# A change to a kernel

A Trainium2 kernel in raw Bass. Each change is traced through the code before it is run; then its result is given, and at the end why.

## The inputs

The reference program's inputs, by name, type and shape:

~~~text
x: float32 [1, 128, 512]
ctx_2048: float32 [1, 12544, 512]
L0_xattn_ln_w: float32 [512]
L0_xattn_ln_b: float32 [512]
L0_xattn_wq: float32 [2048, 512]
L0_xattn_wq_scale: float32 []
L0_xattn_q_in_scale: float32 [512]
L0_xattn_wqx: float32 [2048, 512]
L0_xattn_wqx_scale: float32 []
L0_xattn_qx_in_scale: float32 [512]
L0_xattn_wk: float32 [1024, 512]
L0_xattn_wk_scale: float32 []
L0_xattn_k_in_scale: float32 [512]
L0_xattn_wv: float32 [1024, 512]
L0_xattn_wv_scale: float32 []
L0_xattn_v_in_scale: float32 [512]
L0_xattn_w_kv_x: float32 [2048, 512]
L0_xattn_qln_w: float32 [128]
L0_xattn_qln_b: float32 [128]
L0_xattn_kln_w: float32 [128]
L0_xattn_kln_b: float32 [128]
L0_xattn_qxln_w: float32 [128]
L0_xattn_qxln_b: float32 [128]
L0_xattn_kxln_w: float32 [128]
L0_xattn_kxln_b: float32 [128]
L0_xattn_wproj: float32 [512, 4096]
L0_xattn_proj_w_scale: float32 []
L0_xattn_proj_in_scale: float32 []
L0_xattn_proj_smooth: float32 [4096]
L0_attn_ln_g: float32 [512]
L0_attn_ln_b: float32 [512]
L0_attn_Wq: float32 [512, 512]
L0_attn_bq: float32 [512]
L0_attn_Wk: float32 [512, 512]
L0_attn_bk: float32 [512]
L0_attn_Wv: float32 [512, 512]
L0_attn_bv: float32 [512]
L0_attn_Wo: float32 [512, 512]
L0_attn_bo: float32 [512]
L0_ffn_wg: float32 [32, 512]
L0_ffn_w1: float32 [32, 512, 192]
L0_ffn_v1: float32 [32, 512, 192]
L0_ffn_w2: float32 [32, 192, 512]
~~~

## The kernel

This version passes the check below. Parts that the changes do not touch are left out, as marked.

~~~python
from contextlib import ExitStack
import concourse.bass as bass
from concourse import mybir
ALU = mybir.AluOpType
ACT = mybir.ActivationFunctionType
AX = mybir.AxisListType.X
F32 = mybir.dt.float32
F16 = mybir.dt.float16
BF16 = mybir.dt.bfloat16
I32 = mybir.dt.int32
P = 128
T = 128
C = 512
NC = C // P
D = 128
NH = 16
G = 8
HPG = NH // G
S_CTX = 12544
TILES = 7
BLK = TILES * P
NBLK = S_CTX // BLK
HALF = BLK // 2
EPS = 1e-5
FP8_MAX = 448.0
W_UP = 256.0
V_UP = 16.0
Q_UP = 16.0
P_UP = 4096.0
UNITS = [(0, 1), (2, 3), (4, 5), (6,)]
TURNS = [(0, 4), (4, 7)]
SH = 16
SD = C // SH
E = 32
K_TOP = 8
F = 192
SLOTS = 8
BIG = 1e30
COLS = {}
# ... lines 40 to 46 left out
N_COLS = _at
SCALARS = ("wq", "wqx", "wk", "wv", "proj_w", "proj_in")
ROWS = 2 * C + len(SCALARS)
LN_AT = {"qx": 0, "k": NH, "q": NH + G}
N_LN = 2 * NH + G
PIECES = (1, 2, 3, 0)
LO_DVE = 3
def build(nc, x, ctxT, wqT, wqxT, wkT, wvT, wkvT, wprojT, cols_in, rows_in, Wq, Wk, Wv, Wo, wgT, w1v1, w2, out):
    with ExitStack() as ctx:
        named = {}
        def sem(name):
            if name not in named:
                named[name] = ctx.enter_context(nc.semaphore(name))
            return named[name]
# ... lines 61 to 64 left out
            def __init__(self, at):
                self.at = at
            def put(self, name, shape, dt):
                n = size[dt]
                for k in shape[1:]:
                    n *= k
                t = nc.alloc_sbuf_tensor_at(name, shape, dt, offset=self.at)
                self.at += (n + 31) // 32 * 32
                assert self.at <= limit, (name, self.at, limit)
                return t
# ... lines 75 to 78 left out
        rcp_in = small.put("rcp_in", [P, 4 * NC + 2 * NH], F32)
# ... lines 80 to 104 left out
        qx_affine = small.put("qx_affine", [P, 2], F32)
# ... lines 106 to 113 left out
        def expert_slot(place, k):
            return (place.put(f"w1v1_{k}", [P, NC, 2 * F], F32), place.put(f"w2a_{k}", [P, C], F32),
                    place.put(f"w2b_{k}", [P, C], F32))
# ... lines 117 to 126 left out
        cq_c = pb.put("cq_c", [P, NH, T], F32)
        cq_bf = Place(b0).put("cq_bf", [P, NH, T], BF16)
        cq_f = Place(b0 + NH * T * 4).put("cq_f", [P, NH, T], F32)
        pb = Place(b0 + NC * NH * D * 4)
        wkv_s = pb.put("wkv_s", [P, NC, 2 * G * D], F32)
# ... lines 132 to 137 left out
        coreq = pm.put("coreq", [P, NH, T], F32)
        w_hl = pm.put("w_hl", [P, 2, NC, G, 2 * D], F16)
        ctx_s = pm.put("ctx_s", [P, NC, BLK], F32)
        qx_hl = pm.put("qx_hl", [P, 2, NH, T], F16)
# ... lines 142 to 151 left out
        acc = pm.put("acc", [P, NH, D], F32)
# ... lines 153 to 161 left out
        qx_sb = pa.put("qx_sb", [P, NH, D], F32)
        k_sb = pa.put("k_sb", [P, G, D], F32)
        assert pa.at <= m_pr
        qx_full = y_f
# ... lines 166 to 195 left out
        SLOT_AFTER = ["context", "context", "proj", "proj", "proj", "proj", "proj", "proj"]
        ps = ctx.enter_context(nc.psum_tensor("ps", [P, 8, 512], F32))
        KV, TT, SS, OO = 0, 2, 5, 7
        def col(name, k=0):
            return cols[:, COLS[name][0] + k:COLS[name][0] + k + 1]
        def scalar(name):
            k = 2 * C + SCALARS.index(name)
            return rows[:, k:k + 1]
        def count(b, g, per_step, k):
            return b * (G * per_step) + (g * per_step + k)
        def on(b, g, k):
            return (b, g + k) if g + k < G else (b + 1, g + k - G)
        block = ctx.enter_context(nc.Block())
        @block.sync
        def _(sp):
# ... lines 211 to 218 left out
            sp.dma_start(wq_s[:, :, :], wqT.rearrange("(c p) n -> p c n", p=P)).then_inc(sem("wq_in"), 16)
            sp.wait_ge(sem("kproj_mm"), 2)
            sp.wait_ge(sem("vproj_mm"), 2)
            for half in range(2):
                n = slice(half * G * D, (half + 1) * G * D)
                sp.dma_start(wkv_s[:, :, n], wkvT.rearrange("(c p) n -> p c n", p=P)[:, :, n]).then_inc(sem(f"wkv_in{half}"), 16)
            sp.wait_ge(sem("coreq"), 1)
            sp.wait_ge(sem("wkv_lo_dve"), LO_DVE)
            sp.wait_ge(sem("wkv_lo_pool"), G - LO_DVE)
            sp.dma_start(wproj_s[:, :, :], wprojT.rearrange("(c p) n -> p c n", p=P)).then_inc(sem("wproj_in"), 16)
            with sp.Fori(0, NBLK - 1) as b:
                sp.wait_ge(sem("ctx_split"), b * TILES + TILES)
                sp.dma_start(ctx_s[:, :, :], ctx_view[:, :, bass.ds(b * BLK + BLK, BLK)]).then_inc(sem("ctx_in"), 16)
            def load_expert(slot, e):
                w13, wa, wb = slots[slot]
                s = sem(f"expert_in{slot}")
                sp.dma_start(w13[:, :, :], w1v1[e].rearrange("(c p) f -> p c f", p=P)).then_inc(s, 16)
                sp.dma_start(wa[:, :], w2[e][0:P, :]).then_inc(s, 16)
                sp.dma_start(wb[0:F - P, :], w2[e][P:F, :]).then_inc(s, 16)
# ... lines 238 to 240 left out
            load_expert(0, 0)
            sp.wait_ge(sem("o_done"), NBLK * NH + 1)
            sp.dma_start(wg_s[:, :, :], wgT.rearrange("(c p) n -> p c n", p=P)).then_inc(sem("wg_in"), 16)
            sp.wait_ge(sem("proj_mm"), 1)
# ... lines 245 to 259 left out
        def _(pe):
            def transposes(dst_bank, src, n, signal, group=4):
                for k in range(n):
                    mm = pe.transpose(ps[:, dst_bank + k // group, (k % group) * P:(k % group + 1) * P], src(k), ident[:, :])
                    if k % group == group - 1 or k == n - 1:
                        mm.then_inc(sem(signal), 1)
            def project(bank, xT, w, n_blocks, signal):
                for n in range(n_blocks):
                    for c in range(NC):
                        mm = pe.matmul(ps[:, bank + n, :], xT[:, c, :], w[:, c, n * 512:(n + 1) * 512],
                                       start=(c == 0), stop=(c == NC - 1))
                    mm.then_inc(sem(signal), 1)
            pe.wait_ge(sem("ident"), 1)
            pe.wait_ge(sem("xn2"), 1)
            transposes(0, lambda k: xn[:, k * P:(k + 1) * P], NC, "xnT_mm")
            pe.wait_ge(sem("xq"), 1)
            pe.wait_ge(sem("wqx_in"), 16)
            project(4, xq[:, NC:2 * NC, :], wqx_s, 4, "qxproj_mm")
            pe.wait_ge(sem("xq"), 2)
            pe.wait_ge(sem("wk_in"), 16)
            project(0, xq[:, 2 * NC:3 * NC, :], wk_s, 2, "kproj_mm")
            pe.wait_ge(sem("xq"), 3)
            pe.wait_ge(sem("wv_in"), 16)
            project(2, xq[:, 3 * NC:4 * NC, :], wv_s, 2, "vproj_mm")
            pe.wait_ge(sem("qx_hat"), 4)
            transposes(4, lambda k: qx_sb[:, k, :], NH, "qxhatT_mm")
            pe.wait_ge(sem("k_hat"), 2)
            transposes(0, lambda k: k_sb[:, k, :], G, "khatT_mm")
            pe.wait_ge(sem("xq"), 4)
            pe.wait_ge(sem("wq_in"), 16)
            pe.wait_ge(sem("qxhatT"), 4)
            project(4, xq[:, 0:NC, :], wq_s, 4, "qproj_mm")
            def own_q_turn():
                for n in range(4):
                    pe.wait_ge(sem("q_hat"), n + 1)
                    for k in range(4 * n, 4 * n + 4):
                        mm = pe.transpose(ps[:, 4 + n, (k % 4) * D:(k % 4 + 1) * D], q_sb[:, k, :], ident[:, :])
                    mm.then_inc(sem("qhatT_mm"), 1)
            def own_scores():
                pe.wait_ge(sem("khatT"), 2)
                for h in range(NH):
                    if h % 4 == 0:
                        pe.wait_ge(sem("qhatT"), h // 4 + 1)
                    mm = pe.matmul(ps[:, 4 + h // 4, (h % 4) * T:(h % 4 + 1) * T], qT[:, h, :],
                                   khatT[:, (h // HPG) * P:(h // HPG + 1) * P], start=True, stop=True)
                mm.then_inc(sem("own_scores_mm"), 1)
            def own_p_turn():
                for n in range(4):
                    pe.wait_ge(sem("own_probs"), 4 * n + 4)
                    for k in range(4 * n, 4 * n + 4):
                        mm = pe.transpose(ps[:, 4 + n, (k % 4) * T:(k % 4 + 1) * T], probs[:, k, :], ident[:, :])
                    mm.then_inc(sem("own_probsT_mm"), 1)
            def own_outputs():
                for h in range(NH):
                    if h % 4 == 0:
                        pe.wait_ge(sem("own_probsT"), h // 4 + 1)
                    if h == 0:
                        pe.wait_ge(sem("v_sb"), 2)
                    mm = pe.matmul(ps[:, 4 + h // 4, (h % 4) * D:(h % 4 + 1) * D], probsT[:, h, :],
                                   v_sb[:, (h // HPG) * D:(h // HPG + 1) * D], start=True, stop=True)
                    if h % 4 == 3:
                        mm.then_inc(sem("own_pv_mm"), 1)
            def own_o_turn():
                pe.wait_ge(sem("core"), 1)
                transposes(4, lambda k: q_sb[:, k, :], NH, "coreT_mm")
            def kv_unit(b, g, u, in_block=None):
                if g == 0:
                    pe.wait_ge(sem("ctx_split"), b * TILES + (UNITS[u][-1] + 1))
                first = isinstance(b, int) and b == 0 and g == 0 and u < 2
                if not first:
                    pe.wait_ge(sem("k_norm"), count(b, g, 4, u - 1))
                for i, t in enumerate(UNITS[u]):
                    o = ps[:, KV + u % 2, i * 2 * D:(i + 1) * 2 * D]
                    for c in range(NC):
                        for xp, wp in ((0, 0), (0, 1), (1, 0)):
                            mm = pe.matmul(o, ctx_hl[:, xp, c, t * P:(t + 1) * P], w_hl[:, wp, c, g, :],
                                           start=(c == 0 and xp + wp == 0), stop=(c == NC - 1 and xp == 1))
                mm.then_inc(sem("kv_mm"), 1)
            def k_turn(b, g, ring_full=True, banks=(TT + 1, TT + 2)):
                pe.wait_ge(sem("k_norm"), count(b, g, 4, 4))
                for j, (t0, t1) in enumerate(TURNS):
                    if j == 1 and ring_full:
                        pe.wait_ge(sem("p_lo"), count(b, g - 2, 4, 3))
                    for t in range(t0, t1):
                        mm = pe.transpose(ps[:, banks[j], (t - t0) * P:(t - t0 + 1) * P], kn[:, g % 2, t * P:(t + 1) * P], ident[:, :])
                    mm.then_inc(sem("k_turn_mm"), 1)
            def scores(b, g, h):
                head = g * HPG + h
                if h == 0:
                    pe.wait_ge(sem("k_lo"), count(b, g, 2, 2))
                else:
                    pe.wait_ge(sem("probs"), count(b, g, 2, 1))
                for qp, kp in ((0, 0), (0, 1), (1, 0)):
                    for half in range(2):
                        mm = pe.matmul(ps[:, SS + half, 0:HALF], qx_hl[:, qp, head, :],
                                       khT[:, g % 2, kp, half * HALF:(half + 1) * HALF],
                                       start=(qp + kp == 0), stop=(qp == 1), skip_group_check=True)
                mm.then_inc(sem("scores_mm"), 1)
# ... lines 358 to 368 left out
            def outputs(b, g, h):
                pe.wait_ge(sem("p_lo"), count(b, g, 4, 2 * h + 2))
                if h == 0:
                    pe.wait_ge(sem("v_lo"), count(b, g, 4, 4))
                pe.wait_ge(sem("o_done"), count(b, g, 2, h + 1))
                for t in range(TILES):
                    tile = slice(t * P, (t + 1) * P)
                    pe.matmul(ps[:, OO, 0:2 * D].rearrange("p (a d) -> p a d", a=2), prT[:, h, 0, tile], vhl[:, g % 4, :, tile],
                              start=(t == 0), stop=False)
                    mm = pe.matmul(ps[:, OO, 0:D], prT[:, h, 1, tile], vhl[:, g % 4, 0, tile], start=False, stop=(t == TILES - 1))
                mm.then_inc(sem("pv_mm"), 1)
            def x_turn(g):
                pe.wait_ge(sem("xout"), g + 1)
                if g < G - 1:
                    pe.wait_ge(sem("p_lo"), count(NBLK - 1, g + 1, 4, 2))
                for h in range(HPG):
                    mm = pe.transpose(ps[:, TT + 1, h * T:(h + 1) * T], acc[:, g * HPG + h, :], ident[:, :])
                mm.then_inc(sem("x_turn_mm"), 1)
# ... lines 387 to 399 left out
            def step(b, g, last):
                ahead = G - g if last else NBLK * G
                scores(b, g, 1)
                if last and g == G - 1:
                    pe.wait_ge(sem("x_taken"), G - 2)
                p_turn(b, g, 0, ahead > 1)
                if ahead > 2:
                    kv_unit(*on(b, g, 2), 1)
                    kv_unit(*on(b, g, 2), 2)
                if last and ahead <= 2:
                    out_project(3)
                if last and g:
                    x_turn(g - 1)
                if last and ahead <= 2:
                    out_project(3)
                p_turn(b, g, 1, ahead > 1)
                outputs(b, g, 0)
                if ahead > 2:
                    kv_unit(*on(b, g, 2), 3)
                if ahead > 1:
                    scores(*on(b, g, 1), 0)
                if last and ahead <= 3:
                    out_project(4 if ahead == 3 else 7)
                if ahead > 3:
                    kv_unit(*on(b, g, 3), 0)
                if ahead > 2:
                    if last and g:
                        pe.wait_ge(sem("x_taken"), g)
                    k_turn(b, g + 2)
                outputs(b, g, 1)
            pe.wait_ge(sem("khatT"), 2)
            pe.wait_ge(sem("wkv_lo_dve"), 1)
            kv_unit(0, 0, 0)
            kv_unit(0, 0, 1)
            own_q_turn()
            kv_unit(0, 0, 2)
            own_scores()
            kv_unit(0, 0, 3)
            pe.wait_ge(sem("wkv_lo_dve"), 2)
            kv_unit(0, 1, 0)
            pe.wait_ge(sem("v_sb"), 2)
            k_turn(0, 0, ring_full=False, banks=(TT + 1, TT))
            own_p_turn()
            kv_unit(0, 1, 1)
            own_outputs()
            kv_unit(0, 1, 2)
            own_o_turn()
            kv_unit(0, 1, 3)
            pe.wait_ge(sem("wkv_lo_dve"), 3)
            kv_unit(0, 2, 0)
            pe.wait_ge(sem("k_full"), 2)
            k_turn(0, 1, ring_full=False, banks=(TT + 1, TT))
            pe.wait_ge(sem("qx_lo"), 4)
            pe.wait_ge(sem("coreT"), NH)
            scores(0, 0, 0)
            pe.wait_ge(sem("k_full"), 4)
            pe.wait_ge(sem("wkv_lo_pool"), G - LO_DVE)
            with pe.Fori(0, NBLK - 1) as b:
                for g in range(G):
                    step(b, g, False)
            for g in range(G):
                step(NBLK - 1, g, True)
            out_project(2 * NH - HPG - projected[0])
# ... lines 463 to 465 left out
            pe.wait_ge(sem("a_xn"), 1)
            transposes(0, lambda k: a_xn[:, k * P:(k + 1) * P], NC, "a_xT_mm")
            pe.wait_ge(sem("a_xT"), NC)
            for k, (w, signal) in enumerate(((0, "a_QT_mm"), (1, "a_KT_mm"))):
# ... lines 470 to 510 left out
                def up(k):
                    pe.wait_ge(sem(f"expert_in{k}"), it * 48 + 48)
                    if k >= 2:
                        pe.wait_ge(sem("hid"), it * SLOTS + (k - 1))
                    for c in range(NC):
                        mm = pe.matmul(ps[:, 2 + k % 2, 0:2 * F], a_xT[:, c, :], slots[k][0][:, c, :],
                                       start=(c == 0), stop=(c == NC - 1))
                    mm.then_inc(sem("up_mm"), 1)
                def turn(k):
                    pe.wait_ge(sem("hid"), it * SLOTS + (k + 1))
                    if k >= 2:
                        pe.wait_ge(sem("hidT"), it * (2 * SLOTS) + (2 * k - 2))
                    pe.transpose(ps[:, 4 + k % 2, 0:T], hid[:, k % 2, 0:P], ident[:, :])
                    pe.transpose(ps[0:F - P, 4 + k % 2, T:2 * T], hid[:, k % 2, P:F], ident[:, :]).then_inc(sem("hid_turn_mm"), 1)
                def down(k):
                    pe.wait_ge(sem("hidT"), it * (2 * SLOTS) + (2 * k + 2))
                    pe.matmul(ps[:, 6, :], hidT[:, k % 2, 0, :], slots[k][1][:, :], start=(k == 0), stop=False)
                    pe.matmul(ps[:, 6, :], hidT[0:F - P, k % 2, 1, :], slots[k][2][0:F - P, :], start=False,
                              stop=(k == SLOTS - 1)).then_inc(sem("y_mm"), 1)
# ... lines 530 to 539 left out
        def _(act):
            def ctx_high(b, t):
                if t == 0:
                    act.wait_ge(sem("ctx_in"), b * 16 + 16)
                sl = slice(t * P, (t + 1) * P)
                act.activation(ctx_hl[:, 0, :, sl], ctx_s[:, :, sl], ACT.Copy).then_inc(sem("ctx_high"), 1)
            for n, piece in enumerate(PIECES):
                act.wait_ge(sem("y_f"), n + 1)
                for k in range(piece * NC, (piece + 1) * NC):
                    ins = act.activation(xq[:, k, :], y_f[:, k, :], ACT.Copy, scale=cols[:, k:k + 1])
                ins.then_inc(sem("xq"), 1)
            def normalise(tag, n, dst, bank):
                act.wait_ge(sem(f"own_{tag}_mul"), n + 1)
                for h in range(4):
                    k = LN_AT[tag] + 4 * n + h
                    ins = act.activation(dst[:, 4 * n + h, :], ps[:, bank + n, h * D:(h + 1) * D], ACT.Identity,
                                         bias=head_add[:, k:k + 1], scale=head_mul[:, k:k + 1])
                ins.then_inc(sem(f"{tag}_hat"), 1)
            for n in range(4):
                normalise("qx", n, qx_sb, 4)
            for n in range(2):
                normalise("k", n, k_sb, 0)
            for t in range(TILES):
                ctx_high(0, t)
            for n in range(2):
                act.wait_ge(sem("vproj_mm"), n + 1)
                act.activation(v_sb[:, n * 512:(n + 1) * 512], ps[:, 2 + n, :], ACT.Copy, scale=scalar("wv")).then_inc(sem("v_sb"), 1)
            act.wait_ge(sem("qx_affine"), 1)
            for n in range(4):
                act.wait_ge(sem("qxhatT_mm"), n + 1)
                src = ps[:, 4 + n, :].rearrange("p (a d) -> p a d", d=D)
                act.activation(qx_hl[:, 0, 4 * n:4 * n + 4, :], src, ACT.Identity, bias=qx_affine[:, 1:2], scale=qx_affine[:, 0:1])
                act.activation(qx_full[:, 4 * n:4 * n + 4, :], src, ACT.Identity, bias=qx_affine[:, 1:2], scale=qx_affine[:, 0:1])\
                   .then_inc(sem("qxhatT"), 1)
            for n in range(2):
                act.wait_ge(sem("khatT_mm"), n + 1)
                act.activation(khatT[:, n * 512:(n + 1) * 512], ps[:, n, :], ACT.Identity, bias=col("kln_b"),
                               scale=col("kln_w")).then_inc(sem("khatT"), 1)
            def wkv_high(g):
                if g % (G // 2) == 0:
                    act.wait_ge(sem(f"wkv_in{g // (G // 2)}"), 16)
                act.activation(w_hl[:, 0, :, g, :], wkv_s[:, :, g * 2 * D:(g + 1) * 2 * D], ACT.Copy, scale=W_UP)\
                   .then_inc(sem("wkv_hi"), 1)
            for n in range(4):
                if n < LO_DVE:
                    wkv_high(n)
                normalise("q", n, q_sb, 4)
            def own_turned(dst, n, signal, **affine):
                act.wait_ge(sem(f"{signal}_mm"), n + 1)
                act.activation(dst[:, 4 * n:4 * n + 4, :], ps[:, 4 + n, :].rearrange("p (a d) -> p a d", d=D),
                               ACT.Identity if affine else ACT.Copy, **affine).then_inc(sem(signal), 1)
            def v_high(b, g, u):
                act.wait_ge(sem("kv_mm"), count(b, g, 4, u + 1))
                n, t0 = len(UNITS[u]), UNITS[u][0]
                act.activation(vhl[:, g % 4, 0, t0 * P:(t0 + n) * P].rearrange("p (t d) -> p t d", d=D),
                               ps[:, KV + u % 2, 0:n * 2 * D].rearrange("p (t k d) -> p t k d", k=2, d=D)[:, :, 1, :], ACT.Copy,
                               scale=V_UP / W_UP).then_inc(sem("v_hi"), 1)
            def k_affine(b, g, first=False, banks=(TT + 1, TT + 2)):
                for j, (t0, t1) in enumerate(TURNS):
                    src = ps[:, banks[j], 0:(t1 - t0) * P]
                    act.wait_ge(sem("k_turn_mm"), count(b, g, 2, j + 1))
                    act.activation(khT[:, g % 2, 0, t0 * P:t1 * P], src, ACT.Identity, bias=col("kxln_b"),
                                   scale=col("kxln_w")).then_inc(sem("k_hi"), 1)
                    if not first:
                        act.wait_ge(sem("k_lo"), count(b, g, 2, j - 1))
                    act.activation(kfull[:, t0 * P:t1 * P], src, ACT.Identity, bias=col("kxln_b"),
                                   scale=col("kxln_w")).then_inc(sem("k_full"), 1)
            def exps(b, g, h):
                head = g * HPG + h
                act.wait_ge(sem("nm_new"), count(b, g, 2, h + 1))
                act.activation(pr[:, h, :].rearrange("p (a n) -> p a n", a=2), ps[:, SS:SS + 2, 0:HALF], ACT.Exp,
                               bias=nm_new[:, head:head + 1], scale=1.0 / Q_UP,
                               accum_out=rsum[:, head:head + 1]).then_inc(sem("probs"), 1)
                act.activation(alpha[:, head:head + 1], nm_old[:, head:head + 1], ACT.Exp, bias=nm_new[:, head:head + 1],
                               scale=-1.0).then_inc(sem("alpha"), 1)
            def p_high(b, g, h):
                for j, (t0, t1) in enumerate(TURNS):
                    act.wait_ge(sem("p_turn_mm"), count(b, g, 4, 2 * h + j + 1))
                    act.activation(prT[:, h, 0, t0 * P:t1 * P], ps[:, TT + (2 * h + j) % 3, 0:(t1 - t0) * P], ACT.Copy,
                                   scale=P_UP).then_inc(sem("p_hi"), 1)
            def step(b, g, last):
                ahead = G - g if last else NBLK * G
                split_on = g == G - 3 and not last
                def split(u):
                    if split_on:
                        act.wait_ge(sem("kv_mm"), count(b, G - 1, 4, u + 1))
                        for t in UNITS[u]:
                            ctx_high(b + 1, t)
                split(0)
                p_high(b, g, 0)
                exps(b, g, 1)
                if ahead > 2:
                    v_high(*on(b, g, 2), 1)
                    split(1)
                    v_high(*on(b, g, 2), 2)
                p_high(b, g, 1)
                split(2)
                if ahead > 2:
                    v_high(*on(b, g, 2), 3)
                split(3)
                if ahead > 1:
                    exps(*on(b, g, 1), 0)
                if ahead > 3:
                    v_high(*on(b, g, 3), 0)
                if ahead > 2:
                    k_affine(*on(b, g, 2))
            v_high(0, 0, 0)
            v_high(0, 0, 1)
            for n in range(4):
                own_turned(qT, n, "qhatT", bias=col("qln_b"), scale=col("qln_w"))
            v_high(0, 0, 2)
            v_high(0, 0, 3)
            wkv_high(3)
            act.wait_ge(sem("own_nmax"), 1)
            for h in range(NH):
                act.activation(probs[:, h, :], ps[:, 4 + h // 4, (h % 4) * T:(h % 4 + 1) * T], ACT.Exp, bias=nmx[:, h:h + 1],
                               scale=D ** -0.5, accum_out=den[:, h:h + 1]).then_inc(sem("own_probs"), 1)
            v_high(0, 1, 0)
            k_affine(0, 0, first=True, banks=(TT + 1, TT))
            for n in range(4):
                own_turned(probsT, n, "own_probsT")
            v_high(0, 1, 1)
            wkv_high(4)
            wkv_high(5)
            v_high(0, 1, 2)
            wkv_high(6)
            wkv_high(7)
            v_high(0, 1, 3)
            v_high(0, 2, 0)
            k_affine(0, 1, banks=(TT + 1, TT))
            exps(0, 0, 0)
            with act.Fori(0, NBLK - 1) as b:
                for g in range(G):
# ... lines 673 to 679 left out
            for n in range(4):
                act.wait_ge(sem("a_PT_mm"), n + 1)
                act.activation(a_PT[:, 4 * n:4 * n + 4, :], ps[:, n, :].rearrange("p (a d) -> p a d", d=T), ACT.Copy)\
                   .then_inc(sem("a_PT"), 1)
            act.wait_ge(sem("e_nmax"), 1)
# ... lines 685 to 692 left out
        def _(pool):
            links = [0]
            def link(ins):
                links[0] += 1
                ins.then_inc(sem("pool_link"), 1)
                pool.wait_ge(sem("pool_link"), links[0])
# ... lines 699 to 706 left out
            def rstds(tag, n):
                pool.wait_ge(sem(f"var_{tag}"), 1)
                link(pool.tensor_scalar(vare[:, 0:n], mv[:, 0:n, 1], EPS, 1.0, ALU.add, ALU.mult))
                pool.tensor_tensor(rstd[:, 0:n], vare[:, 0:n], neghalf[:, 0:n], ALU.pow).then_inc(sem(f"rstd_{tag}"), 1)
# ... lines 711 to 715 left out
            def normaliser(tag, n):
                at = LN_AT[tag] + 4 * n
                k = SCALARS.index("w" + tag)
                sl = slice(at, at + 4)
                pool.wait_ge(sem(f"own_{tag}_var"), n + 1)
                link(pool.tensor_scalar(head_var[:, sl], head_mv[:, sl, 1], wscale2[:, k:k + 1], EPS, ALU.mult, ALU.add))
                link(pool.tensor_tensor(head_rstd[:, sl], head_var[:, sl], neghalf[:, 0:4], ALU.pow))
                pool.tensor_scalar(head_mul[:, sl], head_rstd[:, sl], rows[:, 2 * C + k:2 * C + k + 1], None, ALU.mult)
                link(pool.tensor_scalar(head_neg[:, sl], head_rstd[:, sl], wscale_neg[:, k:k + 1], None, ALU.mult))
                pool.tensor_tensor(head_add[:, sl], head_mv[:, sl, 0], head_neg[:, sl], ALU.mult).then_inc(sem(f"own_{tag}_mul"), 1)
            def split_tile(b, t):
                sl = slice(t * P, (t + 1) * P)
                pool.wait_ge(sem("ctx_high"), b * TILES + (t + 1))
                pool.tensor_tensor(ctx_hl[:, 1, :, sl], ctx_s[:, :, sl], ctx_hl[:, 0, :, sl], ALU.subtract)\
                    .then_inc(sem("ctx_split"), 1)
            for n in range(4):
                normaliser("qx", n)
            for n in range(2):
                normaliser("k", n)
            for t in range(TILES):
                split_tile(0, t)
            for n in range(4):
                normaliser("q", n)
            def wkv_low(g):
                pool.wait_ge(sem("wkv_hi"), g + 1)
                link(pool.tensor_scalar(wkv_s[:, :, g * 2 * D:(g + 1) * 2 * D], wkv_s[:, :, g * 2 * D:(g + 1) * 2 * D], W_UP, None,
                                        ALU.mult))
                pool.tensor_tensor(w_hl[:, 1, :, g, :], wkv_s[:, :, g * 2 * D:(g + 1) * 2 * D], w_hl[:, 0, :, g, :], ALU.subtract)\
                    .then_inc(sem("wkv_lo_pool"), 1)
            def k_rstd(b, g, u):
                n = len(UNITS[u])
                pool.wait_ge(sem("k_var"), count(b, g, 4, u + 1))
                pool.tensor_tensor(kvar[:, u % 2, 0:n], kmv[:, u % 2, 0:n, 1], k_eps[:, 0:n], ALU.add)\
                    .then_inc(sem("k_vare"), 1)
                pool.wait_ge(sem("k_vare"), count(b, g, 4, u + 1))
                pool.tensor_tensor(krstd[:, u % 2, 0:n], kvar[:, u % 2, 0:n], neghalf[:, 0:n], ALU.pow).then_inc(sem("k_rstd"), 1)
            def k_low(b, g):
                for j, (t0, t1) in enumerate(TURNS):
                    sl = slice(t0 * P, t1 * P)
                    pool.wait_ge(sem("k_full"), count(b, g, 2, j + 1))
                    pool.tensor_tensor(khT[:, g % 2, 1, sl], kfull[:, sl], khT[:, g % 2, 0, sl], ALU.subtract)\
                        .then_inc(sem("k_lo"), 1)
            def step(b, g, last):
                ahead = G - g if last else NBLK * G
                def split(u):
                    if g == G - 3 and not last:
                        for t in UNITS[u]:
                            split_tile(b + 1, t)
                split(0)
                if ahead > 2:
                    for u in range(1, len(UNITS)):
                        k_rstd(*on(b, g, 2), u)
                        split(u)
                if ahead > 3:
                    k_rstd(*on(b, g, 3), 0)
                if ahead > 2:
                    k_low(*on(b, g, 2))
            for u in range(len(UNITS)):
                k_rstd(0, 0, u)
            k_low(0, 0)
            wkv_low(3)
            for u in range(len(UNITS)):
                k_rstd(0, 1, u)
                wkv_low(4 + u)
            k_rstd(0, 2, 0)
            k_low(0, 1)
            with pool.Fori(0, NBLK - 1) as b:
                for g in range(G):
                    step(b, g, False)
            for g in range(G):
# ... lines 786 to 789 left out
        def _(dve):
            links = [0]
            def link(ins):
                links[0] += 1
                ins.then_inc(sem("dve_link"), 1)
                dve.wait_ge(sem("dve_link"), links[0])
            def norm_row(tag, dst, src, signal=None):
                link(dve.bn_stats(stat[:, 0, :], src))
                dve.bn_aggr(mv[:, 0, :], stat[:, 0, :]).then_inc(sem(f"var_{tag}"), 1)
                dve.wait_ge(sem(f"var_{tag}"), 1)
                dve.wait_ge(sem(f"rstd_{tag}"), 1)
                ins = dve.tensor_scalar(dst, src, mv[:, 0, 0:1], rstd[:, 0:1], ALU.subtract, ALU.mult)
                if signal:
                    ins.then_inc(sem(signal), 1)
                else:
                    link(ins)
            def head_stats(tag, n, bank):
                dve.wait_ge(sem(f"{tag}proj_mm"), n + 1)
                for h in range(4):
                    ins = dve.bn_stats(head_stat[:, LN_AT[tag] + 4 * n + h, :], ps[:, bank + n, h * D:(h + 1) * D])
                link(ins)
                for h in range(4):
                    ins = dve.bn_aggr(head_mv[:, LN_AT[tag] + 4 * n + h, :], head_stat[:, LN_AT[tag] + 4 * n + h, :])
                ins.then_inc(sem(f"own_{tag}_var"), 1)
            def round_fp8(y_bf_, y_f_, y_c_):
                link(dve.tensor_copy(y_f_, y_bf_))
                link(dve.tensor_scalar(y_c_.bitcast(I32), y_f_.bitcast(I32), 0x7F800000, None, ALU.bitwise_and))
                link(dve.tensor_scalar(y_c_, y_c_, 2.0 ** -6, 1.5 * 2.0 ** 20, ALU.max, ALU.mult))
                link(dve.tensor_tensor(y_f_, y_f_, y_c_, ALU.add))
                return dve.tensor_tensor(y_f_, y_f_, y_c_, ALU.subtract)
# ... lines 820 to 828 left out
            for piece in PIECES:
# ... lines 830 to 834 left out
                link(dve.tensor_scalar(y_bf[:, part, :], xq[:, part, :], -FP8_MAX, None, ALU.max))
                round_fp8(y_bf[:, part, :], y_f[:, part, :], xq[:, part, :]).then_inc(sem("y_f"), 1)
            dve.tensor_scalar(qx_affine[:, :], cols[:, COLS["qxln_w"][0]:COLS["qxln_b"][1]], Q_UP * D ** -0.5, None, ALU.mult)\
                .then_inc(sem("qx_affine"), 1)
            dve.memset(nm_old[:, :], BIG)
# ... lines 840 to 844 left out
            for n in range(4):
                sl = slice(4 * n, 4 * n + 4)
                dve.wait_ge(sem("qxhatT"), n + 1)
                dve.tensor_tensor(qx_hl[:, 1, sl, :], qx_full[:, sl, :], qx_hl[:, 0, sl, :], ALU.subtract).then_inc(sem("qx_lo"), 1)
            def wkv_low(g):
                dve.wait_ge(sem("wkv_hi"), g + 1)
                dve.scalar_tensor_tensor(out=w_hl[:, 1, :, g, :], in0=wkv_s[:, :, g * 2 * D:(g + 1) * 2 * D], scalar=W_UP,
                                         in1=w_hl[:, 0, :, g, :], op0=ALU.mult, op1=ALU.subtract).then_inc(sem("wkv_lo_dve"), 1)
            for n in range(4):
                if n < LO_DVE:
                    wkv_low(n)
                head_stats("q", n, 4)
            def own_max():
                dve.wait_ge(sem("own_scores_mm"), 1)
                link(dve.tensor_reduce(mx[:, :].rearrange("p (a b) -> p a b", a=4),
                                       ps[:, 4:8, :].rearrange("p a (b n) -> p a b n", b=4), AX, ALU.max))
                dve.tensor_scalar(nmx[:, :], mx[:, :], -D ** -0.5, None, ALU.mult).then_inc(sem("own_nmax"), 1)
            def own_divide():
                dve.wait_ge(sem("own_probs"), NH)
                link(dve.reciprocal(rden[:, :], den[:, :]))
                for h in range(NH):
                    dve.wait_ge(sem("own_pv_mm"), h // 4 + 1)
                    ins = dve.tensor_scalar(q_sb[:, h, :], ps[:, 4 + h // 4, (h % 4) * D:(h % 4 + 1) * D], rden[:, h:h + 1], None, ALU.mult)
                ins.then_inc(sem("core"), 1)
            def own_take():
                for h in range(NH):
                    dve.wait_ge(sem("coreT_mm"), h // 4 + 1)
                    dve.tensor_scalar(cq_c[:, h, :], ps[:, 4 + h // 4, (h % 4) * T:(h % 4 + 1) * T],
                                      rcp_in[:, 4 * NC + h:4 * NC + h + 1], FP8_MAX, ALU.mult, ALU.min).then_inc(sem("coreT"), 1)
            def own_round():
                dve.wait_ge(sem("coreT"), NH)
                link(dve.tensor_scalar(cq_bf[:, :, :], cq_c[:, :, :], -FP8_MAX, None, ALU.max))
                link(round_fp8(cq_bf[:, :, :], cq_f[:, :, :], cq_c[:, :, :]))
                dve.tensor_copy(coreq[:, :, :], cq_f[:, :, :]).then_inc(sem("coreq"), 1)
            def unit_out(b, g, u):
                n, t0 = len(UNITS[u]), UNITS[u][0]
                bank = ps[:, KV + u % 2, :]
                dve.wait_ge(sem("v_hi"), count(b, g, 4, u + 1))
                for i in range(n):
                    ins = dve.bn_stats(kstat[:, u % 2, i, :], bank[:, i * 2 * D:i * 2 * D + D])
                ins.then_inc(sem("k_stat"), 1)
                dve.wait_ge(sem("k_stat"), count(b, g, 4, u + 1))
                dve.scalar_tensor_tensor(
                    out=vhl[:, g % 4, 1, t0 * P:(t0 + n) * P].rearrange("p (t d) -> p t d", d=D),
                    in0=bank[:, 0:n * 2 * D].rearrange("p (t k d) -> p t k d", k=2, d=D)[:, :, 1, :], scalar=V_UP / W_UP,
                    in1=vhl[:, g % 4, 0, t0 * P:(t0 + n) * P].rearrange("p (t d) -> p t d", d=D),
                    op0=ALU.mult, op1=ALU.subtract).then_inc(sem("v_lo"), 1)
                for i in range(n):
                    ins = dve.bn_aggr(kmv[:, u % 2, i, :], kstat[:, u % 2, i, :])
                ins.then_inc(sem("k_var"), 1)
            def unit_norm(b, g, u):
                dve.wait_ge(sem("k_rstd"), count(b, g, 4, u + 1))
                dve.wait_ge(sem("k_var"), count(b, g, 4, u + 1))
                for i, t in enumerate(UNITS[u]):
                    ins = dve.tensor_scalar(kn[:, g % 2, t * P:(t + 1) * P], ps[:, KV + u % 2, i * 2 * D:i * 2 * D + D],
                                            kmv[:, u % 2, i, 0:1], krstd[:, u % 2, i:i + 1], ALU.subtract, ALU.mult)
                ins.then_inc(sem("k_norm"), 1)
            def row_max(b, g, h):
                head = g * HPG + h
                dve.wait_ge(sem("scores_mm"), count(b, g, 2, h + 1))
                dve.tensor_reduce(bmax[:, head:head + 1], ps[:, SS:SS + 2, 0:HALF], mybir.AxisListType.XY, ALU.max)\
                    .then_inc(sem("block_max"), 1)
                dve.wait_ge(sem("block_max"), count(b, g, 2, h + 1))
                dve.tensor_scalar(nm_new[:, head:head + 1], bmax[:, head:head + 1], -1.0 / Q_UP, nm_old[:, head:head + 1],
                                  ALU.mult, ALU.min).then_inc(sem("nm_new"), 1)
            def p_low(b, g, h):
                for j, (t0, t1) in enumerate(TURNS):
                    dve.wait_ge(sem("p_hi"), count(b, g, 4, 2 * h + j + 1))
                    dve.scalar_tensor_tensor(out=prT[:, h, 1, t0 * P:t1 * P],
                                             in0=ps[:, TT + (2 * h + j) % 3, 0:(t1 - t0) * P], scalar=P_UP,
                                             in1=prT[:, h, 0, t0 * P:t1 * P], op0=ALU.mult, op1=ALU.subtract)\
                        .then_inc(sem("p_lo"), 1)
            def carry(b, g, h):
# ... lines 918 to 924 left out
                dve.wait_ge(sem("o_part"), count(b, g, 2, h + 1))
                dve.tensor_tensor(acc[:, head, :], ps[:, OO, D:2 * D], acc[:, head, :], ALU.add).then_inc(sem("o_done"), 1)
                dve.tensor_copy(nm_old[:, head:head + 1], nm_new[:, head:head + 1]).then_inc(sem("state"), 1)
            def x_scale(g):
                heads = slice(g * HPG, (g + 1) * HPG)
                dve.wait_ge(sem("state"), count(NBLK - 1, g, 2, 2))
                link(dve.reciprocal(rden[:, heads], lsum[:, heads]))
                for h in range(g * HPG, (g + 1) * HPG):
                    ins = dve.tensor_scalar(acc[:, h, :], acc[:, h, :], rden[:, h:h + 1], 1.0 / (V_UP * P_UP), ALU.mult, ALU.mult)
                ins.then_inc(sem("xout"), 1)
            def x_take(g):
                dve.wait_ge(sem("x_turn_mm"), g + 1)
                for h in range(HPG):
                    k = 4 * NC + NH + g * HPG + h
                    ins = dve.tensor_scalar(z_c[:, h, :], ps[:, TT + 1, h * T:(h + 1) * T], rcp_in[:, k:k + 1], FP8_MAX,
                                            ALU.mult, ALU.min)
                ins.then_inc(sem("x_taken"), 1)
            def x_round(g):
                heads = slice(g * HPG, (g + 1) * HPG)
                dve.wait_ge(sem("x_taken"), g + 1)
                link(dve.tensor_scalar(z_bf[:, :, :], z_c[:, :, :], -FP8_MAX, None, ALU.max))
                link(round_fp8(z_bf[:, :, :], z_f[:, :, :], z_c[:, :, :]))
                dve.tensor_copy(acc[:, heads, :], z_f[:, :, :]).then_inc(sem("xoutq"), 1)
            def step(b, g, last):
                ahead = G - g if last else NBLK * G
                row_max(b, g, 1)
                if last and g:
                    x_scale(g - 1)
                p_low(b, g, 0)
                if ahead > 2:
                    unit_out(*on(b, g, 2), 1)
                    unit_norm(*on(b, g, 2), 1)
                    unit_out(*on(b, g, 2), 2)
                if last and g:
                    x_take(g - 1)
                p_low(b, g, 1)
                if ahead > 2:
                    unit_norm(*on(b, g, 2), 2)
                carry(b, g, 0)
                if ahead > 2:
                    unit_out(*on(b, g, 2), 3)
                if ahead > 1:
                    row_max(*on(b, g, 1), 0)
                if ahead > 2:
                    unit_norm(*on(b, g, 2), 3)
                if last and g:
                    x_round(g - 1)
                if ahead > 3:
                    unit_out(*on(b, g, 3), 0)
                carry(b, g, 1)
                if ahead > 3:
                    unit_norm(*on(b, g, 3), 0)
            def unit(b, g, u):
                unit_out(b, g, u)
                unit_norm(b, g, u)
            unit(0, 0, 0)
            unit(0, 0, 1)
            unit(0, 0, 2)
            own_max()
            unit(0, 0, 3)
            unit(0, 1, 0)
            unit(0, 1, 1)
            own_divide()
            unit(0, 1, 2)
            own_take()
            unit(0, 1, 3)
            unit(0, 2, 0)
            dve.memset(acc[:, :, :], 0.0).then_inc(sem("o_done"), 1)
            dve.wait_ge(sem("o_done"), 1)
            row_max(0, 0, 0)
            own_round()
            with dve.Fori(0, NBLK - 1) as b:
                for g in range(G):
                    step(b, g, False)
            for g in range(G):
                step(NBLK - 1, g, True)
            x_scale(G - 1)
# ... lines 1002 to 1020 left out
            for j in range(4):
# ... lines 1022 to 1026 left out
                link(dve.tensor_reduce(mx[:, strip], a_P[:, j, :, :], AX, ALU.max))
                dve.tensor_scalar(nmx[:, strip], mx[:, strip], -1.0, None, ALU.mult).then_inc(sem("a_nmax"), 1)
            dve.wait_ge(sem("a_probs"), SH)
            link(dve.reciprocal(rden[:, :], den[:, :]))
# ... lines 1031 to 1044 left out
            link(dve.tensor_reduce(mx[:, 0:1], ps[:, 1, 0:E], AX, ALU.max))
            dve.tensor_scalar(nmx[:, 0:1], mx[:, 0:1], -1.0, None, ALU.mult).then_inc(sem("e_nmax"), 1)
            dve.wait_ge(sem("e_exp"), 1)
            link(dve.reciprocal(rden[:, 0:1], den[:, 0:1]))
# ... lines 1049 to 1053 left out
            link(dve.scalar_tensor_tensor(out=gate[:, :], in0=gate2[:, :], scalar=0.0, in1=gate[:, :], op0=ALU.is_lt, op1=ALU.mult))
            dve.tensor_scalar(gate[:, :], gate[:, :], rden[:, 0:1], None, ALU.mult).then_inc(sem("gate"), 1)
            dve.wait_ge(sem("gate"), 1)
            dve.memset(ysum[:, :], 0.0).then_inc(sem("ysum"), 1)
            with dve.Fori(0, E // SLOTS) as it:
                def turned(k):
                    dve.wait_ge(sem("hid_turn_mm"), it * SLOTS + (k + 1))
                    if k >= 2:
                        dve.wait_ge(sem("y_mm"), it * SLOTS + (k - 1))
                    dve.tensor_copy(hidT[:, k % 2, 0, :], ps[:, 4 + k % 2, 0:T]).then_inc(sem("hidT"), 1)
                    dve.tensor_copy(hidT[0:F - P, k % 2, 1, :], ps[0:F - P, 4 + k % 2, T:2 * T]).then_inc(sem("hidT"), 1)
# ... lines 1065 to 1079 left out
def kernel(**inputs):
# ... lines 1081 to 1084 left out
    def columns(v):
        return v.reshape(-1, P).T
# ... lines 1087 to 1104 left out
    args = [nc.dram_tensor(k, v.shape, mybir.dt.from_np(v.dtype), kind="ExternalInput").ap() for k, v in arrays.items()]
    args.append(nc.dram_tensor("out_0", (T, C), F32, kind="ExternalOutput").ap())
# ... lines 1107 to 1110 left out
~~~

## The check

Each version is built for the chip and then run in the instruction-level simulator with its race detector on. The run must end, and the outputs must be finite and agree with the reference within bounds. A version can fail by a data race, a semaphore race, a deadlock, NaN or inf, wrong values, a read of memory that it has not written, or a refusal by the build. The simulator fills memory that was never written with NaN and refuses most reads of bytes that still belong to an earlier tile.

## Change 1, to the kernel above

~~~diff
--- before.py
+++ after.py
@@ -50,7 +50,6 @@
 LN_AT = {"qx": 0, "k": NH, "q": NH + G}
 N_LN = 2 * NH + G
 PIECES = (1, 2, 3, 0)
-LO_DVE = 3
 def build(nc, x, ctxT, wqT, wqxT, wkT, wvT, wkvT, wprojT, cols_in, rows_in, Wq, Wk, Wv, Wo, wgT, w1v1, w2, out):
     with ExitStack() as ctx:
         named = {}
@@ -222,9 +221,8 @@
             for half in range(2):
                 n = slice(half * G * D, (half + 1) * G * D)
                 sp.dma_start(wkv_s[:, :, n], wkvT.rearrange("(c p) n -> p c n", p=P)[:, :, n]).then_inc(sem(f"wkv_in{half}"), 16)
-            sp.wait_ge(sem("coreq"), 1)
-            sp.wait_ge(sem("wkv_lo_dve"), LO_DVE)
-            sp.wait_ge(sem("wkv_lo_pool"), G - LO_DVE)
+            sp.wait_ge(sem("coreq"), 4)
+            sp.wait_ge(sem("wkv_lo"), G)
             sp.dma_start(wproj_s[:, :, :], wprojT.rearrange("(c p) n -> p c n", p=P)).then_inc(sem("wproj_in"), 16)
             with sp.Fori(0, NBLK - 1) as b:
                 sp.wait_ge(sem("ctx_split"), b * TILES + TILES)
@@ -278,11 +276,11 @@
             pe.wait_ge(sem("xq"), 2)
             pe.wait_ge(sem("wk_in"), 16)
             project(0, xq[:, 2 * NC:3 * NC, :], wk_s, 2, "kproj_mm")
+            pe.wait_ge(sem("qx_hat"), 4)
+            transposes(4, lambda k: qx_sb[:, k, :], NH, "qxhatT_mm")
             pe.wait_ge(sem("xq"), 3)
             pe.wait_ge(sem("wv_in"), 16)
             project(2, xq[:, 3 * NC:4 * NC, :], wv_s, 2, "vproj_mm")
-            pe.wait_ge(sem("qx_hat"), 4)
-            transposes(4, lambda k: qx_sb[:, k, :], NH, "qxhatT_mm")
             pe.wait_ge(sem("k_hat"), 2)
             transposes(0, lambda k: k_sb[:, k, :], G, "khatT_mm")
             pe.wait_ge(sem("xq"), 4)
@@ -428,14 +426,14 @@
                     k_turn(b, g + 2)
                 outputs(b, g, 1)
             pe.wait_ge(sem("khatT"), 2)
-            pe.wait_ge(sem("wkv_lo_dve"), 1)
+            pe.wait_ge(sem("wkv_lo"), 1)
             kv_unit(0, 0, 0)
             kv_unit(0, 0, 1)
             own_q_turn()
             kv_unit(0, 0, 2)
             own_scores()
             kv_unit(0, 0, 3)
-            pe.wait_ge(sem("wkv_lo_dve"), 2)
+            pe.wait_ge(sem("wkv_lo"), 2)
             kv_unit(0, 1, 0)
             pe.wait_ge(sem("v_sb"), 2)
             k_turn(0, 0, ring_full=False, banks=(TT + 1, TT))
@@ -445,15 +443,15 @@
             kv_unit(0, 1, 2)
             own_o_turn()
             kv_unit(0, 1, 3)
-            pe.wait_ge(sem("wkv_lo_dve"), 3)
+            pe.wait_ge(sem("wkv_lo"), 3)
             kv_unit(0, 2, 0)
             pe.wait_ge(sem("k_full"), 2)
             k_turn(0, 1, ring_full=False, banks=(TT + 1, TT))
             pe.wait_ge(sem("qx_lo"), 4)
-            pe.wait_ge(sem("coreT"), NH)
+            pe.wait_ge(sem("coreT"), 4)
             scores(0, 0, 0)
             pe.wait_ge(sem("k_full"), 4)
-            pe.wait_ge(sem("wkv_lo_pool"), G - LO_DVE)
+            pe.wait_ge(sem("wkv_lo"), G)
             with pe.Fori(0, NBLK - 1) as b:
                 for g in range(G):
                     step(b, g, False)
@@ -559,18 +557,18 @@
                 normalise("qx", n, qx_sb, 4)
             for n in range(2):
                 normalise("k", n, k_sb, 0)
+            act.wait_ge(sem("qx_affine"), 1)
+            for n in range(4):
+                act.wait_ge(sem("qxhatT_mm"), n + 1)
+                src = ps[:, 4 + n, :].rearrange("p (a d) -> p a d", d=D)
+                act.activation(qx_hl[:, 0, 4 * n:4 * n + 4, :], src, ACT.Identity, bias=qx_affine[:, 1:2], scale=qx_affine[:, 0:1])
+                act.activation(qx_full[:, 4 * n:4 * n + 4, :], src, ACT.Identity, bias=qx_affine[:, 1:2], scale=qx_affine[:, 0:1])\
+                   .then_inc(sem("qxhatT"), 1)
             for t in range(TILES):
                 ctx_high(0, t)
             for n in range(2):
                 act.wait_ge(sem("vproj_mm"), n + 1)
                 act.activation(v_sb[:, n * 512:(n + 1) * 512], ps[:, 2 + n, :], ACT.Copy, scale=scalar("wv")).then_inc(sem("v_sb"), 1)
-            act.wait_ge(sem("qx_affine"), 1)
-            for n in range(4):
-                act.wait_ge(sem("qxhatT_mm"), n + 1)
-                src = ps[:, 4 + n, :].rearrange("p (a d) -> p a d", d=D)
-                act.activation(qx_hl[:, 0, 4 * n:4 * n + 4, :], src, ACT.Identity, bias=qx_affine[:, 1:2], scale=qx_affine[:, 0:1])
-                act.activation(qx_full[:, 4 * n:4 * n + 4, :], src, ACT.Identity, bias=qx_affine[:, 1:2], scale=qx_affine[:, 0:1])\
-                   .then_inc(sem("qxhatT"), 1)
             for n in range(2):
                 act.wait_ge(sem("khatT_mm"), n + 1)
                 act.activation(khatT[:, n * 512:(n + 1) * 512], ps[:, n, :], ACT.Identity, bias=col("kln_b"),
@@ -581,8 +579,8 @@
                 act.activation(w_hl[:, 0, :, g, :], wkv_s[:, :, g * 2 * D:(g + 1) * 2 * D], ACT.Copy, scale=W_UP)\
                    .then_inc(sem("wkv_hi"), 1)
             for n in range(4):
-                if n < LO_DVE:
-                    wkv_high(n)
+                wkv_high(n)
+            for n in range(4):
                 normalise("q", n, q_sb, 4)
             def own_turned(dst, n, signal, **affine):
                 act.wait_ge(sem(f"{signal}_mm"), n + 1)
@@ -649,7 +647,8 @@
                 own_turned(qT, n, "qhatT", bias=col("qln_b"), scale=col("qln_w"))
             v_high(0, 0, 2)
             v_high(0, 0, 3)
-            wkv_high(3)
+            for n in range(4, G):
+                wkv_high(n)
             act.wait_ge(sem("own_nmax"), 1)
             for h in range(NH):
                 act.activation(probs[:, h, :], ps[:, 4 + h // 4, (h % 4) * T:(h % 4 + 1) * T], ACT.Exp, bias=nmx[:, h:h + 1],
@@ -659,11 +658,7 @@
             for n in range(4):
                 own_turned(probsT, n, "own_probsT")
             v_high(0, 1, 1)
-            wkv_high(4)
-            wkv_high(5)
             v_high(0, 1, 2)
-            wkv_high(6)
-            wkv_high(7)
             v_high(0, 1, 3)
             v_high(0, 2, 0)
             k_affine(0, 1, banks=(TT + 1, TT))
@@ -736,12 +731,6 @@
                 split_tile(0, t)
             for n in range(4):
                 normaliser("q", n)
-            def wkv_low(g):
-                pool.wait_ge(sem("wkv_hi"), g + 1)
-                link(pool.tensor_scalar(wkv_s[:, :, g * 2 * D:(g + 1) * 2 * D], wkv_s[:, :, g * 2 * D:(g + 1) * 2 * D], W_UP, None,
-                                        ALU.mult))
-                pool.tensor_tensor(w_hl[:, 1, :, g, :], wkv_s[:, :, g * 2 * D:(g + 1) * 2 * D], w_hl[:, 0, :, g, :], ALU.subtract)\
-                    .then_inc(sem("wkv_lo_pool"), 1)
             def k_rstd(b, g, u):
                 n = len(UNITS[u])
                 pool.wait_ge(sem("k_var"), count(b, g, 4, u + 1))
@@ -773,10 +762,10 @@
             for u in range(len(UNITS)):
                 k_rstd(0, 0, u)
             k_low(0, 0)
-            wkv_low(3)
             for u in range(len(UNITS)):
                 k_rstd(0, 1, u)
-                wkv_low(4 + u)
+            pool.wait_ge(sem("own_pv_mm"), 4)
+            pool.memset(acc[:, :, :], 0.0).then_inc(sem("o_done"), 1)
             k_rstd(0, 2, 0)
             k_low(0, 1)
             with pool.Fori(0, NBLK - 1) as b:
@@ -849,10 +838,9 @@
             def wkv_low(g):
                 dve.wait_ge(sem("wkv_hi"), g + 1)
                 dve.scalar_tensor_tensor(out=w_hl[:, 1, :, g, :], in0=wkv_s[:, :, g * 2 * D:(g + 1) * 2 * D], scalar=W_UP,
-                                         in1=w_hl[:, 0, :, g, :], op0=ALU.mult, op1=ALU.subtract).then_inc(sem("wkv_lo_dve"), 1)
-            for n in range(4):
-                if n < LO_DVE:
-                    wkv_low(n)
+                                         in1=w_hl[:, 0, :, g, :], op0=ALU.mult, op1=ALU.subtract).then_inc(sem("wkv_lo"), 1)
+            for n in range(4):
+                wkv_low(n)
                 head_stats("q", n, 4)
             def own_max():
                 dve.wait_ge(sem("own_scores_mm"), 1)
@@ -866,16 +854,18 @@
                     dve.wait_ge(sem("own_pv_mm"), h // 4 + 1)
                     ins = dve.tensor_scalar(q_sb[:, h, :], ps[:, 4 + h // 4, (h % 4) * D:(h % 4 + 1) * D], rden[:, h:h + 1], None, ALU.mult)
                 ins.then_inc(sem("core"), 1)
-            def own_take():
-                for h in range(NH):
-                    dve.wait_ge(sem("coreT_mm"), h // 4 + 1)
-                    dve.tensor_scalar(cq_c[:, h, :], ps[:, 4 + h // 4, (h % 4) * T:(h % 4 + 1) * T],
-                                      rcp_in[:, 4 * NC + h:4 * NC + h + 1], FP8_MAX, ALU.mult, ALU.min).then_inc(sem("coreT"), 1)
-            def own_round():
-                dve.wait_ge(sem("coreT"), NH)
-                link(dve.tensor_scalar(cq_bf[:, :, :], cq_c[:, :, :], -FP8_MAX, None, ALU.max))
-                link(round_fp8(cq_bf[:, :, :], cq_f[:, :, :], cq_c[:, :, :]))
-                dve.tensor_copy(coreq[:, :, :], cq_f[:, :, :]).then_inc(sem("coreq"), 1)
+            def own_take(n):
+                dve.wait_ge(sem("coreT_mm"), n + 1)
+                for h in range(4 * n, 4 * n + 4):
+                    ins = dve.tensor_scalar(cq_c[:, h, :], ps[:, 4 + n, (h % 4) * T:(h % 4 + 1) * T],
+                                            rcp_in[:, 4 * NC + h:4 * NC + h + 1], FP8_MAX, ALU.mult, ALU.min)
+                ins.then_inc(sem("coreT"), 1)
+            def own_round(n):
+                sl = slice(4 * n, 4 * n + 4)
+                dve.wait_ge(sem("coreT"), n + 1)
+                link(dve.tensor_scalar(cq_bf[:, sl, :], cq_c[:, sl, :], -FP8_MAX, None, ALU.max))
+                link(round_fp8(cq_bf[:, sl, :], cq_f[:, sl, :], cq_c[:, sl, :]))
+                dve.tensor_copy(coreq[:, sl, :], cq_f[:, sl, :]).then_inc(sem("coreq"), 1)
             def unit_out(b, g, u):
                 n, t0 = len(UNITS[u]), UNITS[u][0]
                 bank = ps[:, KV + u % 2, :]
@@ -978,21 +968,27 @@
                 unit_out(b, g, u)
                 unit_norm(b, g, u)
             unit(0, 0, 0)
+            wkv_low(4)
             unit(0, 0, 1)
+            wkv_low(5)
             unit(0, 0, 2)
             own_max()
             unit(0, 0, 3)
+            wkv_low(6)
             unit(0, 1, 0)
+            wkv_low(7)
             unit(0, 1, 1)
             own_divide()
             unit(0, 1, 2)
-            own_take()
+            for n in range(4):
+                own_take(n)
             unit(0, 1, 3)
+            own_round(0)
             unit(0, 2, 0)
-            dve.memset(acc[:, :, :], 0.0).then_inc(sem("o_done"), 1)
-            dve.wait_ge(sem("o_done"), 1)
+            own_round(1)
             row_max(0, 0, 0)
-            own_round()
+            own_round(2)
+            own_round(3)
             with dve.Fori(0, NBLK - 1) as b:
                 for g in range(G):
                     step(b, g, False)
~~~

### Trace

1. Hunks in order.
 - `LO_DVE` goes.
 - SP: the `wproj` load waits `coreq` 4 and `wkv_lo` G.
 - PE: the 16 `qxhatT` transposes (banks 4-7) move ahead of the v projection (banks 2-3).
 - PE: waits renamed to `wkv_lo` at 1, 2, 3 and G; `coreT` wait becomes 4.
 - ACT: `qxhatT` affines (`qx_hl`, `qx_full`) move ahead of `ctx_high(0, t)` and `v_sb`.
 - ACT: `wkv_high(0..3)` now all precede `normalise("q", ...)`; `wkv_high(4..7)` now follow `v_high(0, 0, 3)`; the later calls go.
 - Pool: `wkv_low` goes; a wait on `own_pv_mm` 4 and a memset of `acc` with `o_done` come in.
 - DVE: `wkv_low` signals `wkv_lo` and covers all eight groups, 4 to 7 placed between units; `own_take` and `own_round` go by quarters; the `acc` memset and its `o_done` wait go.

2. SP load of `wproj_s`. `coreq` gets one increment per `own_round(n)`, four in all, from DVE alone. `wkv_lo` gets one per `wkv_low(g)`, eight in all, from DVE alone. ACT's reads of `wkv_s` signal `wkv_hi`, which each `wkv_low` waits on. The constants 4 and G match the increments. How `out_project` waits on `coreq` is left out; its weight load, at least, is issued only after the fourth increment.

3. PE transposes moved up. They still wait `qx_hat` 4, so ACT has read banks 4-7, and DVE's statistics precede that through `own_qx_mul`. Does the earlier `qx_full` write hit live `y_f` bytes? `qx_full = y_f`; ACT itself performed the last `y_f` reads in the `xq` loop, after `y_f` reached 4, and ahead of its `qx_hat` increments; PE waits `qx_hat` 4 before the transposes, and ACT waits `qxhatT_mm` before it writes `qx_full`. Does `qx_hl` now land on `wv_s`, which the v projection still has to read? `qx_hl` comes from `pm`; the placement of `wv_s` is left out. `wkv_s` at `b0 + NC * NH * D * 4` is loaded only after `kproj_mm` 2 and `vproj_mm` 2, which fits `wk_s` and `wv_s` lying there, but no printed line proves it. This stays unproved, without printed evidence of an overlap.

4. Does the moved pair wait in a circle? ACT: `normalise` for qx and k, then `qxhatT_mm`. PE: qx projection, k projection, then the transposes. ACT's k normalisation needs `kproj_mm`, already issued before the transposes. `vproj_mm` then follows on PE with `xq` 3, and all four `xq` increments come at the head of ACT. No cycle here.

5. The q phase. ACT `wkv_high(0)` waits `wkv_in0`; SP issues that after `vproj_mm` 2, independent of q. `wkv_hi` reaches 4 before `normalise("q", 0)`. DVE runs `wkv_low(n); head_stats("q", n, 4)` for n = 0..3, needing `wkv_hi` 1 to 4. Pool's q normalisers then get `own_q_var`. PE leaves `wait_ge(sem("wkv_lo"), 1)` after the first. Everything advances to `kv_unit(0, 0, 0)`.

6. Groups 4 to 7, traced by hand. DVE's new order is `unit(0, 0, 0)`, `wkv_low(4)`, `unit(0, 0, 1)`, `wkv_low(5)`, `unit(0, 0, 2)`, `own_max()`. `wkv_low(4)` opens with `dve.wait_ge(sem("wkv_hi"), g + 1)`, that is `wkv_hi` >= 5. Who brings it to 5, and when? ACT after the q phase runs `v_high(0, 0, 0)`, `v_high(0, 0, 1)`, four `own_turned(qT, ...)`, `v_high(0, 0, 2)`, `v_high(0, 0, 3)`, and only then `for n in range(4, G): wkv_high(n)`. Up to there `wkv_hi` is 4.

7. Can ACT get past `v_high(0, 0, 3)`? It waits `kv_mm` >= `count(0, 0, 4, 4)` = 4. PE's `kv_mm` values:
 - `kv_unit(0, 0, 0)` and `(0, 0, 1)`: `first` is true, no `k_norm` wait; `kv_mm` 1 and 2.
 - `kv_unit(0, 0, 2)`: waits `k_norm` >= `count(0, 0, 4, 1)` = 1; `kv_mm` 3.
 - `kv_unit(0, 0, 3)`: waits `k_norm` >= `count(0, 0, 4, 2)` = 2; `kv_mm` 4.
 `k_norm` rises by one in each `unit_norm` on DVE. `unit(0, 0, 0)` makes it 1. The second rise is in `unit(0, 0, 1)`, which stands behind `wkv_low(4)` in DVE's program.

8. Check of each link. `unit(0, 0, 0)` completes: `v_hi` 1 comes from ACT, and `k_rstd` 1 from Pool, whose `k_rstd(0, 0, 0)` needs only `k_var` 1. So `k_norm` = 1 and PE passes `kv_unit(0, 0, 2)`. `own_scores()` needs `qhatT`, which ACT supplies before `v_high(0, 0, 2)`. PE then stops in `kv_unit(0, 0, 3)` at `k_norm` 2. ACT finishes `v_high(0, 0, 2)` and stops in `v_high(0, 0, 3)` at `kv_mm` 4. DVE stops in `wkv_low(4)` at `wkv_hi` 5.

9. Could anything else supply a missing increment? `wkv_hi` is raised only inside `wkv_high`; the ACT lines between the q phase and `own_nmax` are all printed and none calls it sooner. `kv_mm` is raised only in `kv_unit`, `k_norm` only in `unit_norm`. Each engine meets its waits in program order, and the waiting instruction holds the later ones. The cycle is closed: DVE on `wkv_hi` 5, ACT on `kv_mm` 4, PE on `k_norm` 2, back to DVE. In the earlier kernel `unit(0, 0, 1)` directly followed `unit(0, 0, 0)`, with no such wait between.

10. Pool's `acc` memset. Could it make `o_done` ambiguous or race with `acc` readers? `outputs(0, 0, 0)` waits `o_done` >= 1 before the first `pv_mm`; the opening lines of `carry` are left out, but PE cannot produce that product before the memset. Pool reaches it after `k_rstd(0, 1, 3)`, which needs `k_var` from `unit(0, 1, 3)`, placed after every `own_take`. SBUF is a legal destination for GpSimd. No fault is visible, though execution would not arrive here.

11. Quartered rounding. `own_take(n)` waits `coreT_mm` n + 1 and signals `coreT` once, so `coreT` reaches 4; PE's wait at 4 agrees. `own_round(n)` touches only `sl`, each step linked, and all takes precede the first round. Counts agree.

12. Weighing. The unproved `wv_s` placement is only a possibility and has no support in the printed lines. The three-engine cycle of steps 6 to 9 holds on every schedule, in the prologue of the context attention. The forecast is that the run will stop with DVE, ACT and PE waiting on each other: a deadlock.

Verdict before the run: it deadlocks (chance of passing: 2 in 100).

### Result

The version deadlocked.

~~~text
DeadlockException: Deadlock detected!
simulate(): machine quiescent with 59 timeline(s) still parked — deadlock:
  core 0 I-184: parked on SemWait { wait: SyncWait { sync_type: semaphore, id: 112, ant_name: Some("coreq"), wait_mode: sem_ge_imm, wait_value: Some(4), wait_reg: None }, receive_overhead_ns: 0 }
  core 0 I-3856: parked on SemWait { wait: SyncWait { sync_type: semaphore, id: 116, ant_name: Some("kv_mm"), wait_mode: sem_ge_imm, wait_value: Some(4), wait_reg: None }, receive_overhead_ns: 8 }
  core 0 I-4737: parked on SemWait { wait: SyncWait { sync_type: semaphore, id: 227, ant_name: Some("k_var"), wait_mode: sem_ge_imm, wait_value: Some(2), wait_reg: None }, receive_overhead_ns: 35 }
[cut]
~~~

## Trying a fix

Steps 6 to 9 found this fault. The message's `kv_mm` 4 is ACT in `v_high(0, 0, 3)`; `k_var` 2 is Pool in `k_rstd(0, 0, 1)`, and `coreq` 4 is SP, both held by DVE. DVE's `wkv_hi` 5 must come before that `kv_mm` wait; the printed excerpt is cut.

~~~diff
--- before.py
+++ after.py
@@ -647,7 +647,7 @@
                 own_turned(qT, n, "qhatT", bias=col("qln_b"), scale=col("qln_w"))
             v_high(0, 0, 2)
-            v_high(0, 0, 3)
             for n in range(4, G):
                 wkv_high(n)
+            v_high(0, 0, 3)
             act.wait_ge(sem("own_nmax"), 1)
             for h in range(NH):
~~~

ACT reaches `wkv_high(4)` after `v_high(0, 0, 2)`, whose `kv_mm` 3 needs only `k_norm` 1. All four later highs then wait only on the second weight load, so DVE passes `wkv_low(4)` and `wkv_low(5)`. Semaphore totals and space stay unchanged. The remaining risk is a race hidden behind the deadlock, from the earlier `qx_hl` writes or Pool's `acc` memset in left-out placements; the printed waits order the known uses. Chance of passing: 87 in 100.

The patched version passed the check.

The pass confirms that the deadlock is gone and that no race or wrong value hid behind it in the simulator; the patched version was not run on a chip. The patch cures the fault. It gives up the place of `v_high(0, 0, 3)` ahead of the four highs and of their `wkv_in1` wait. Moving `wkv_low(4)` behind `unit(0, 0, 1)` would also open the cycle. The forecast's race risk was a guess about left-out placements.

## Why change 1 failed

The rule comes from the code: a wait on a counter needs an increment that can be reached without passing that wait.

In the first kernel DVE ran `wkv_low` 0 to 2 before the units, and Pool did 3 to 7 later, so nothing on DVE between `unit(0, 0, 0)` and `unit(0, 0, 1)` waited for `wkv_hi`.

A chip would hang too: the Trainium skill's page on debugging hangs names unsatisfiable semaphore waits as a cause (not run).

The trace in hindsight. Steps 6 to 9 decided it, and they hold. The printed part of the message shows the ACT link; the DVE and PE links are read from the code.

Step 3 left open whether `qx_hl` overlaps `wv_s`, whose placement is left out. The patched version keeps that move, so the check finds no fault there. Step 10 rested partly on the left-out opening lines of `carry`; the Pool memset is also kept in the patched version, as is the quartered rounding of steps 2 and 11.

To carry over. When work on one engine is moved between units that feed a cross-engine chain, compare the counter it waits for with where the producing engine's own program issues that increment, and whether that place lies behind something the moved work holds back.
